# A change to a kernel

A Trainium2 kernel in raw Bass. Each change is traced through the code before it is run; then its result is given, and at the end why.

## The kernel

This version passes the check below. Parts that the changes do not touch are left out, as marked.

~~~python
from collections import deque
from contextlib import ExitStack
import concourse.bass as bass
from concourse import mybir
import numpy as np
P = 128
B, S, D = 2, 1024, 256
TOK = B * S
KD = D // P
NT = S // P
TT = TOK // P
CH = 512
# ... lines 13 to 23 left out
EXPERTS = 8
# ... lines 25 to 63 left out
    def sb(name, shape, dt=F32):
        return ctx.enter_context(nc.sbuf_tensor(name, shape, dt))
# ... lines 66 to 108 left out
def norm_stats(nc, dve, step, x, stats, mv, n, parts=P):
# ... lines 110 to 114 left out
def norm_apply(nc, dve, step, out, x, mv, rstd, std, n, parts=P):
# ... lines 116 to 121 left out
def plan_cross(units):
# ... lines 123 to 196 left out
    ends = [(rings[i][0], rings[i][1], TT - CT + i) for i in range(3)] + [(0, None, TT - 1)]
# ... lines 198 to 201 left out
def cross16(nc, c, name, x_in, x_out, w, gate, ctx_t, mask=None, slots_out=None):
# ... lines 203 to 210 left out
    with ExitStack() as ctx:
        def sb(n, shape, dt=F32):
            return ctx.enter_context(nc.sbuf_tensor(f"{name}_{n}", shape, dt))
# ... lines 214 to 219 left out
        x, xn, xT = sb("x", [P, TT, D]), sb("xn", [P, 2, CT, D]), sb("xT", [P, KD, TOK])
# ... lines 221 to 236 left out
        names = ("c_loaded q_loaded k_loaded v_loaded o_loaded bias_loaded mask_loaded rows_set W_set bias_ready var_ready pool_step size_ready xn_ready job_psum "
# ... lines 238 to 268 left out
        def _(pool):
            step = Tally(pool, s["pool_step"])
# ... lines 271 to 281 left out
            def norm(n):
                mean, var = mv[:, n, :, 0], mv[:, n, :, 1]
                pool.wait_ge(s["var_ready"], n + 1)
# ... lines 285 to 290 left out
                pool.tensor_scalar(lean[:, n, :], lean[:, n, :], -1.0, None, ALU.mult).then_inc(s["size_ready"], 1)
# ... lines 292 to 427 left out
        def _(act):
            def normalise(n):
                act.wait_ge(s["size_ready"], n + 1)
# ... lines 431 to 435 left out
            def evacuate(ps, m, kind, at):
                act.wait_ge(s["job_psum"], m)
                if kind == "kc":
# ... lines 439 to 441 left out
                    for q in range(lo, hi):
                        ins = nc.scalar.activation(K[:, q, :], ps[:, (q - lo) * NK:(q - lo + 1) * NK], ACT.Identity, bias=bqk[:, 4 + q:5 + q])
                elif kind == "vc":
                    ins = nc.scalar.activation(V[0:SC, at[0], :], ps[0:SC, :], ACT.Copy)
                elif kind == "xt":
                    n, k = at
                    ins = nc.scalar.activation(xT[:, k, n * CH:(n + 1) * CH], ps, ACT.Copy)
                else:
# ... lines 450 to 453 left out
                    ins = nc.scalar.activation(Q[u % QS][:], ps, ACT.Identity, bias=bqk[:, q:q + 1], scale=0.25)
# ... lines 455 to 476 left out
        def _(dve):
            step, div = Tally(dve, s["dve_step"]), Tally(dve, s["div_step"])
            gate_col = c.gates[:, gate:gate + 1]
            def norm(n):
                dve.wait_ge(x_loaded[n], 16)
                if n:
                    dve.wait_ge(s["var_ready"], n)
# ... lines 484 to 488 left out
                ins.then_inc(s["var_ready"], 1)
# ... lines 490 to 655 left out
def self16(nc, c, name, x_in, x_out, w, ln):
# ... lines 657 to 667 left out
    with ExitStack() as ctx:
        def sb(n, shape, dt=F32):
            return ctx.enter_context(nc.sbuf_tensor(f"{name}_{n}", shape, dt))
# ... lines 671 to 676 left out
        x, xn, xT = sb("x", [P, TT, D]), sb("xn", [P, 2, CT, D]), sb("xT", [P, KD, TOK])
# ... lines 678 to 692 left out
        names = ("ln_loaded q_loaded k_loaded v_loaded o_loaded bias_loaded rows_set bias_ready var_ready pool_step size_ready xn_act xn_pool x1_ready job_psum "
# ... lines 694 to 722 left out
        def _(pool):
            step = Tally(pool, s["pool_step"])
# ... lines 725 to 727 left out
            def norm(n):
                mean, var = mv[:, n, :, 0], mv[:, n, :, 1]
                pool.wait_ge(s["var_ready"], n + 1)
# ... lines 731 to 736 left out
                pool.tensor_scalar(lean[:, n, :], lean[:, n, :], -1.0, None, ALU.mult).then_inc(s["size_ready"], 1)
                if n >= 2:
                    pool.wait_ge(s["size_ready"], n + 1)
# ... lines 740 to 750 left out
            def first_norm(n):
                mean, var = mv[:, n, :, 0], mv[:, n, :, 1]
                if n < 2:
                    pool.wait_ge(s["xn_act"], n + 1)
# ... lines 755 to 792 left out
        def _(pe):
            def turn_x(out, n, k):
                if n < 2:
                    pe.wait_ge(s["xn_act"], n + 1)
# ... lines 797 to 899 left out
        def _(act):
            def normalise(n):
                act.wait_ge(s["size_ready"], n + 1)
                for t in range(CT):
                    ins = nc.scalar.activation(xn[:, n, t, :], x[:, n * CT + t, :], ACT.Identity, scale=size[:, n, t:t + 1], bias=lean[:, n, t:t + 1])
                ins.then_inc(s["xn_act"], 1)
            def evacuate(ps, m, kind, at):
                act.wait_ge(s["job_psum"], m)
                if kind == "xt":
# ... lines 909 to 911 left out
                    ins = nc.scalar.activation(xT[:, k, n * CH:(n + 1) * CH], ps, ACT.Identity, bias=lnw[:, k, 1:2], scale=lnw[:, k, 0:1])
                elif kind == "v":
                    b, t, n = at
                    act.wait_ge(s["rows_set"], 3 if b == 0 else 5)
                    ins = nc.scalar.activation(V[:, b, t:t + n, :].rearrange("p t (h d) -> p (t h) d", d=32)[:, :, 0:16],
                                               ps[:, 0:n * D].rearrange("p (h d) -> p h d", d=16), ACT.Copy)
                else:
                    g, lo, wide = at
                    q = g % QUADS
                    if kind == "q":
                        if g == 0:
                            act.wait_ge(s["bias_ready"], 1)
                        ins = nc.scalar.activation(Q[g % 2][:, lo:lo + wide], ps[:, 0:wide], ACT.Identity, bias=bqk[:, q:q + 1], scale=0.25)
                    else:
                        ins = nc.scalar.activation(K[g % 2][:, lo:lo + wide], ps[:, 0:wide], ACT.Identity, bias=bqk[:, 4 + q:5 + q])
# ... lines 927 to 948 left out
        def _(dve):
            step, div = Tally(dve, s["dve_step"]), Tally(dve, s["div_step"])
            def norm(n):
                dve.wait_ge(x_loaded[n], 16)
                if n:
                    dve.wait_ge(s["var_ready"], n)
# ... lines 955 to 959 left out
                ins.then_inc(s["var_ready"], 1)
# ... lines 961 to 995 left out
            def add_out(out, dves, n, b, t):
                tile = x[:, b * NT + t, :]
                dve.wait_ge(s["out_psum"], n)
                dve.wait_ge(s["x1_ready"], TT if b else NT)
# ... lines 1000 to 1029 left out
        for at, k, after in waiting[:n]:
# ... lines 1031 to 1129 left out
def cross64(nc, c, name, x_in, x_out, w_qkv, w_o, gate, ctx_in, mask, mask_t, ln, rms=None, out_ln=None, out_b=None):
# ... lines 1131 to 1146 left out
    with ExitStack() as ctx:
        def sb(n, shape, dt=F32):
            return ctx.enter_context(nc.sbuf_tensor(f"{name}_{n}", shape, dt))
        x, lT = sb("x", [P, TT, D]), sb("lT", [P, KD, TOK])
# ... lines 1151 to 1154 left out
        acc = sb("acc", [P, TT, D])
# ... lines 1156 to 1193 left out
        names = ("c_loaded ln_loaded rest_loaded mask_loaded rows_set mrow_ready gates_ready w_loaded0 w_loaded1 cx_ready "
                 "cvar_ready csize_ready var_ready size_ready pool_step xn_ready proj_done slot_done0 slot_done1 q_ready k_ready kc_ready qb_ready kb_ready kcb_ready "
# ... lines 1196 to 1237 left out
        def _(pool):
# ... lines 1239 to 1246 left out
            step = Tally(pool, s["pool_step"])
# ... lines 1248 to 1256 left out
            def norm(n):
                pool.wait_ge(s["var_ready"], n + 1)
# ... lines 1259 to 1262 left out
                lean_out(lean[:, n, :], mv[:, n, :, 0], size[:, n, :]).then_inc(s["size_ready"], 1)
# ... lines 1264 to 1475 left out
        def _(act):
            act.wait_ge(s["rows_set"], rows_total)
            def normalise(n):
                if n >= 2:
                    act.wait_ge(s["proj_done"], projected["xt", n - 2])
                act.wait_ge(s["size_ready"], n + 1)
# ... lines 1482 to 1498 left out
            def evacuate(kind, m, at):
                ps, i = s2[m % 2], at % 2
                act.wait_ge(s["proj_done"], projected[kind, at])
                if rms is not None and kind in ("q", "k", "c"):
                    j = "qkc".index(kind)
                    cols = slice(0, SC) if kind == "c" else slice(0, S)
                    nc.scalar.activation(raw_in[j][:, cols], ps[:, cols], ACT.Copy)
                    ins = nc.scalar.activation(sq[j][:, cols], ps[:, cols], ACT.Square, scale=0.125)
                    if kind == "c":
                        ins = nc.scalar.activation(V[i][0:SC, NT, :], ps[0:SC, CH:CH + P], ACT.Copy)
                elif kind == "q":
                    nc.scalar.activation(Q[i][:], ps, ACT.Copy, scale=0.125).then_inc(s["q_ready"], 1)
                    ins = nc.scalar.activation(Qb[i][:], ps, ACT.Copy, scale=0.125)
                elif kind == "k":
                    nc.scalar.activation(K[i][:, 0:S], ps, ACT.Copy).then_inc(s["k_ready"], 1)
                    ins = nc.scalar.activation(Kb[i][:, 0:S], ps, ACT.Copy)
                elif kind == "c":
                    nc.scalar.activation(K[i][:, S:n_keys], ps[:, 0:SC], ACT.Copy).then_inc(s["kc_ready"], 1)
                    nc.scalar.activation(Kb[i][:, S:n_keys], ps[:, 0:SC], ACT.Copy).then_inc(s["kcb_ready"], 1)
                    ins = nc.scalar.activation(V[i][0:SC, NT, :], ps[0:SC, CH:CH + P], ACT.Copy)
                else:
                    ins = nc.scalar.activation(V[i][:, 0:NT, :].rearrange("p t d -> p (t d)"), ps, ACT.Copy)
# ... lines 1521 to 1578 left out
        def _(dve):
# ... lines 1580 to 1604 left out
            def norm(n):
                dve.wait_ge(x_loaded[n], 16)
                if n:
                    dve.wait_ge(s["var_ready"], n)
# ... lines 1609 to 1613 left out
                ins.then_inc(s["var_ready"], 1)
# ... lines 1615 to 1777 left out
def ffn0(nc, c, name, x_in, x_out, gate, io):
# ... lines 1779 to 1788 left out
    with ExitStack() as ctx:
        def sb(n, shape, dt=F32):
            return ctx.enter_context(nc.sbuf_tensor(f"{name}_{n}", shape, dt))
        x, xn, xT = sb("x", [P, TT, D]), sb("xn", [P, TT, D]), sb("xT", [P, KD, TOK])
# ... lines 1793 to 1800 left out
        yl, yh = [sb(f"yl{i}", [P, CT, D]) for i in range(2)], sb("yh", [P, TT, D])
        work, dots = sb("work", [P, CT, D]), sb("dots", [P, TT])
# ... lines 1803 to 1806 left out
        t_col, e_col = sb("t_col", [P, TT]), sb("e_col", [P, TT])
        earlier, later, junk = sb("earlier", [P, P]), sb("later", [P, P]), sb("junk", [P, S + 2 * P])
        counts, above, weight = sb("counts", [P, TT, 4]), sb("above", [P, TT]), sb("weight", [P, TT])
# ... lines 1810 to 1813 left out
        names = ("gam_loaded tok_loaded w1_loaded w2_loaded b1_loaded b2_loaded w1_scaled rest_set var_ready pool_step size_ready xn_ready turned xT_ready "
                 "dot_step dot_ready best_ready best_psum peak_ready spread_ready spread_psum all_ready shifted_ready ex_ready "
# ... lines 1816 to 1843 left out
        def _(pool):
            step = Tally(pool, s["pool_step"])
# ... lines 1846 to 1848 left out
            def norm(n):
                var = mv[:, n, :, 1]
                pool.wait_ge(s["var_ready"], n + 1)
# ... lines 1852 to 1858 left out
                pool.tensor_scalar(lean[:, n, :], lean[:, n, :], -1.0, None, ALU.mult).then_inc(s["size_ready"], 1)
# ... lines 1860 to 1862 left out
                pool.tensor_tensor(ratio[:, n, :], ratio[:, n, :], floor[:, n, :], ALU.mult).then_inc(s["size_ready"], 1)
# ... lines 1864 to 1910 left out
        def _(pe):
            def turn(n):
                pe.wait_ge(s["xn_ready"], n + 1)
                if n >= 2:
                    pe.wait_ge(s["xT_ready"], n - 1)
# ... lines 1916 to 1919 left out
            def hidden(n, i, k):
                g = n * H + i
                if k == 0:
                    if n == 0 and i == 0:
                        pe.wait_ge(s["w1_scaled"], 4)
                    if i == 0:
                        pe.wait_ge(s["xT_ready"], n + 1)
# ... lines 1927 to 1950 left out
            def best_rows():
                pe.wait_ge(s["best_ready"], 1)
                pe.wait_ge(s["xT_ready"], NC - 1)
# ... lines 1954 to 1960 left out
            def turn_rows():
                pe.wait_ge(s["t_ready"], 1)
                pe.wait_ge(s["xT_ready"], NC)
                for t in range(TT):
# ... lines 1965 to 1987 left out
        def _(act):
            def normalise(n):
                act.wait_ge(s["size_ready"], 2 * n + 1)
# ... lines 1991 to 1993 left out
            def keep_x(n):
# ... lines 1995 to 1997 left out
                ins.then_inc(s["xT_ready"], 1)
# ... lines 1999 to 2014 left out
            def centre(j):
# ... lines 2016 to 2020 left out
                nc.scalar.activation(ex[:], shifted[:], ACT.Exp).then_inc(s["ex_ready"], 1)
# ... lines 2022 to 2043 left out
        def _(dve):
            step, dot_step, centre_step, rank_step = [Tally(dve, s[n]) for n in ("dve_step", "dot_step", "centre_step", "rank_step")]
            step.add(nc.vector.memset(score[:, :, NT], float(np.log(np.float32(S)))))
            def norm(n):
                dve.wait_ge(x_loaded[n], 16)
                if n:
                    dve.wait_ge(s["var_ready"], n)
# ... lines 2051 to 2055 left out
                ins.then_inc(s["var_ready"], 1)
            def dot(n):
# ... lines 2058 to 2066 left out
                dve.wait_ge(s["size_ready"], 2 * n + 2)
# ... lines 2068 to 2098 left out
            def add_round(j, i, n):
                if i == 0:
                    dve.wait_ge(s["ex_ready"], j + 1)
# ... lines 2102 to 2199 left out
def ffn1(nc, c, name, x_in, x_out, gate, io):
# ... lines 2201 to 2208 left out
    with ExitStack() as ctx:
        def sb(n, shape, dt=F32):
            return ctx.enter_context(nc.sbuf_tensor(f"{name}_{n}", shape, dt))
        x, xn, xq = sb("x", [P, TT, D]), sb("xn", [P, 2, CT, D]), sb("xq", [P, KD, TOK], BF16)
        stats, mv, power = sb("stats", [P, CT, 6]), sb("mv", [P, NC, CT, 2]), sb("power", [P, CT])
        size, lean = sb("size", [P, NC, CT]), sb("lean", [P, NC, CT])
        top, scale, step_size = sb("top", [P, CT]), sb("scale", [P, CT]), sb("step_size", [P, TT])
# ... lines 2216 to 2226 left out
        def ps(n, shape):
            return ctx.enter_context(nc.psum_tensor(f"{name}_{n}", shape, F32))
        up, mixed, rows, misc = [ps(n, [P, 2, 512]) for n in ("up", "mixed", "rows", "misc")]
        names = ("w1_loaded w2_loaded conv_loaded var_ready pool_step size_ready xn_ready quant_step quant_ready turned xq_ready part_ready total_psum mean_ready "
                 "tern_step w1_rounded w2_rounded w1_ready w2_ready taps_ready edges_set step_psum row_ready up_psum h_ready conv_psum tap_done silu_done mag_ready big_done big_psum inv_step shifts_set shifted floored "
# ... lines 2232 to 2256 left out
        def _(pool):
            step = Tally(pool, s["pool_step"])
# ... lines 2259 to 2261 left out
            for i in range(2):
                pool.memset(h[i][:, 0:1], 0.0).then_inc(s["edges_set"], 1)
                pool.memset(h[i][:, S + 1:S + 2], 0.0).then_inc(s["edges_set"], 1)
            step.wait()
            def norm(n):
                mean_x, var = mv[:, n, :, 0], mv[:, n, :, 1]
                pool.wait_ge(s["var_ready"], n + 1)
# ... lines 2269 to 2274 left out
                pool.tensor_scalar(lean[:, n, :], lean[:, n, :], -1.0, None, ALU.mult).then_inc(s["size_ready"], 1)
# ... lines 2276 to 2393 left out
        def _(act):
            def normalise(n):
                act.wait_ge(s["size_ready"], n + 1)
# ... lines 2397 to 2454 left out
        def _(dve):
            step, quant_step, tern_step, inv_step, round_step, x_step = [Tally(dve, s[n]) for n in
                                                                        ("dve_step", "quant_step", "tern_step", "inv_step", "round_step", "x_step")]
            def norm(n):
                dve.wait_ge(x_loaded[n], 16)
                if n:
                    dve.wait_ge(s["var_ready"], n)
# ... lines 2462 to 2466 left out
                ins.then_inc(s["var_ready"], 1)
# ... lines 2468 to 2496 left out
            def spread(g, half):
                b = g // MH
                i, at = 2 * g + half, half * CH
                if i == 0:
                    dve.wait_ge(s["edges_set"], 4)
# ... lines 2502 to 2534 left out
                    return
                dve.wait_ge(s["mag_ready"], g + 1)
                if m > 1:
                    dve.wait_ge(s["big_done"], b * (MH - 1) + m - 1)
                nc.vector.tensor_tensor(big[b][:], big[b][:], mag[:, m % 2, :], ALU.max).then_inc(s["big_done"], 1)
            def rounded(b, m):
                a, n = act_out[(b * MH + m) % KEEP], b * MH + m
                if m == 0:
                    dve.wait_ge(s["rows_psum"], b + 1)
                dve.wait_ge(s["silu_done"], 2 * n + 2)
                dve.wait_ge(s["mag_ready"], n + 1)
                round_step.add(nc.vector.tensor_tensor(a[:], a[:], inverse_rows[b][:].rearrange("p a n -> p (a n)"), ALU.mult))
                round_step.wait()
                nc.vector.tensor_scalar(a[:], a[:], ROUND, ROUND + 127.0, ALU.add, ALU.min).then_inc(s["shifted"], 1)
            def add_out(b):
                inv_step.wait()
                for t in range(NT):
                    dve.wait_ge(s["out_psum"], b * NT + t + 1)
                    tile = x[:, b * NT + t, :]
                    nc.vector.scalar_tensor_tensor(tile, out_of(b, t), back[:, b, t:t + 1], tile, ALU.mult, ALU.add).then_inc(s["x_added"], 1)
            for e in plan:
                if e[0] == "stats":
                    norm(e[1])
                elif e[0] == "quant":
                    quantise(e[1])
                elif e[0] == "sum":
                    add_weights(e[1])
                elif e[0] == "weights":
                    ternary(e[1])
                elif e[0] == "up":
                    spread(*e[1:])
                elif e[0] == "conv":
                    last_tap(*e[1:])
                elif e[0] == "max":
                    largest(e[1])
                elif e[0] == "inv":
                    inverse(e[1])
                elif e[0] == "round":
                    rounded(*e[1:])
                elif e[0] in ("out", "end"):
                    add_out(e[1])
def moe(nc, c, name, x_in, x_out, gate, top, io, w, ln=None, base=None):
    E = EXPERTS
    DH = w["gate"].shape[1] // KD
    MH = DH // P
    ST = SLOTS // P
    TILES = slot_tiles(top)
    assert TILES % 2 == 1
    up = "up" in w
    n_w = 3 if up else 2
    HID = 4
    FAR = float(2 * TILES * SLOTS)
    slots_in, slots_out = io["slots_in"][0:TILES * SLOTS, :], io["slots_out"][0:TILES * SLOTS, :]
    with ExitStack() as ctx:
        def sb(n, shape, dt=F32):
            return ctx.enter_context(nc.sbuf_tensor(f"{name}_{n}", shape, dt))
        def ps(n, shape):
            return ctx.enter_context(nc.psum_tensor(f"{name}_{n}", shape, F32))
        x, xn, xT = sb("x", [P, TT, D]), sb("xn", [P, TT, D]), sb("xT", [P, KD, TOK])
        stats, mv, power = sb("stats", [P, CT, 6]), sb("mv", [P, NC, CT, 2]), sb("power", [P, CT])
        size, lean = sb("size", [P, NC, CT]), sb("lean", [P, NC, CT])
        wr, br = sb("wr", [P, KD, E]), sb("br", [P, E])
        tile_no, part_no = sb("tile_no", [P, TILES]), sb("part_no", [P, 1])
        lg, rank = sb("lg", [P, TT, E]), sb("rank", [P, TT, E])
        cmp_ = sb("cmp", [P, E, NT, E])
        sel, slot, wt = sb("sel", [P, TT, E]), sb("slot", [P, TT, E]), sb("wt", [P, TT, E])
        lead, total = sb("lead", [P, TT]), sb("total", [P, TT])
        tiles_of_e, ends = sb("tiles_of_e", [P, E]), [sb(f"ends{i}", [P, E // 2 + E]) for i in range(2)]
        run = [sb(f"run{i}", [P, NT + TT, E]) for i in range(2)]
        passed_e = sb("passed_e", [P, TILES, E])
        expert = sb("expert", [P, TILES])
        expert_row = sb("expert_row", [P, TILES], U32)
        row_now = [sb(f"row_now{i}", [P, 1], U32) for i in range(2)]
        at, at_row = sb("at", [P, top, TT]), sb("at_row", [P, top, TT], U32)
        share = sb("share", [P, top, TT])
        weight_names = ("gate", "up", "down") if up else ("gate", "down")
        wb = [{n: sb(f"{n}{i}", [P, w[n].shape[1]]) for n in weight_names} for i in range(2)]
        xg = [sb(f"xg{i}", [P, ST, D]) for i in range(2)]
        xgT = [sb(f"xgT{i}", [P, KD, SLOTS]) for i in range(2)]
        hh = sb("hh", [P, MH, SLOTS])
# ... lines 2615 to 2620 stand in the diff
            lnw = sb("lnw", [P, KD, 2])
# ... lines 2622 to 2631 stand in the diff
        s = {n: c.semaphore(f"{name}_{n}") for n in names}
        gathered = [[c.semaphore(f"{name}_gathered{j}{n}") for n in range(NC)] for j in range(top)]
        x_loaded = [c.semaphore(f"{name}_x_loaded{n}") for n in range(NC)]
        consts = [(wr, io[f"{name}_wr"].rearrange("(k p) e -> p k e", p=P)), (br, row_tile(io[f"{name}_br"], P)),
                  (tile_no, row_tile(io["tile_numbers"][0:TILES], P)), (part_no, io["part_numbers"])]
        if ln is not None:
            consts.append((lnw, ln))
        n_cst = 16 * len(consts)
        block = ctx.enter_context(nc.Block())
        @block.sync
        def _(sp):
            def load_x(n):
                sp.dma_start(x[:, n * CT:(n + 1) * CT, :], tiles_of(x_in, n * CH, CT)).then_inc(x_loaded[n], 16)
            load_x(0)
            load_x(1)
            for dst, src in consts:
                sp.dma_start(dst[:], src).then_inc(s["r_loaded"], 16)
            load_x(2)
            load_x(3)
            if base is not None:
                sp.dma_start(base_sb[:], tiles_of(base, 0, TT)).then_inc(s["base_loaded"], 16)
            def load(first, i):
                sp.dma_start(xg[i][:], slots_in[bass.ds(first, SLOTS), :].rearrange("(t p) d -> p t d", p=P)).then_inc(s[f"xg_loaded{i}"], 16)
            def store(first, i):
                sp.dma_start(slots_out[bass.ds(first, SLOTS), :].rearrange("(t p) d -> p t d", p=P), y[i][:]).then_inc(s[f"y_stored{i}"], 16)
            sp.wait_ge(s["scattered0"], 16 * TT)
            load(0, 0)
            if top > 1:
                sp.wait_ge(s["scattered1"], 16 * TT)
            load(SLOTS, 1)
            with sp.Fori(0, (TILES - 3) // 2) as r:
                for i in range(2):
                    v = r * 2 + i
                    ahead, here = sp.snap(v * SLOTS + 2 * SLOTS), sp.snap(v * SLOTS)
                    sp.wait_ge(s["turned"], v + 1)
                    load(ahead, i)
                    sp.wait_ge(s["y_ready"], v + 3)
                    store(here, i)
            for v in range(TILES - 3, TILES):
                if v + 2 < TILES:
                    sp.wait_ge(s["turned"], v + 1)
                    load((v + 2) * SLOTS, v % 2)
                sp.wait_ge(s["y_ready"], v + 3)
                store(v * SLOTS, v % 2)
            for n in range(NC):
                sp.wait_ge(s["out_ready"], n + 1)
                sp.dma_start(tiles_of(x_out, n * CH, CT), x[:, n * CT:(n + 1) * CT, :]).then_inc(s["stored"], 16)
            sp.wait_ge(s["stored"], 16 * NC)
        @block.gpsimd
        def _(pool):
            def fetch(v, i):
                nc.gpsimd.tensor_copy(row_now[i][:], expert_row[:, bass.ds(v, 1)]).then_inc(s["row_taken"], 1)
                pause(pool, s["row_taken"], v + 1, s["pool_passed"])
# ... lines 2685 to 2690 stand in the diff
            pool_step = Tally(pool, s["pool_step"])
            pool_step.add(pool.memset(power[:], -0.5))
            pool_step.wait()
            for n in range(NC):
                pool.wait_ge(s["var_ready"], n + 1)
                pool_step.add(pool.tensor_scalar(size[:, n, :], mv[:, n, :, 1], EPS, None, ALU.add))
                pool_step.wait()
                pool_step.add(pool.tensor_tensor(size[:, n, :], size[:, n, :], power[:], ALU.pow))
                pool_step.wait()
                pool_step.add(pool.tensor_tensor(lean[:, n, :], mv[:, n, :, 0], size[:, n, :], ALU.mult))
                pool_step.wait()
                pool.tensor_scalar(lean[:, n, :], lean[:, n, :], -1.0, None, ALU.mult).then_inc(s["size_ready"], 1)
            pool.wait_ge(s["rows_ready"], 1)
            fetch(0, 0)
            pool.wait_ge(c.cleared, 16)
# ... lines 2706 to 2711 stand in the diff
                for t in range(TT):
                    pool.indirect_dma_start(slots_in, bass.IndirectOffsetOnAxis(at_row[:, 1, t:t + 1], 0), xn[:, t, :], None).then_inc(s["scattered1"], 16)
            with pool.Fori(0, (TILES - 3) // 2) as r:
                for i in range(2):
                    v = r * 2 + i
                    pause(pool, s["down_done"], v + 1, s["pool_passed"])
                    fetch(v + 2, i)
            pool.wait_ge(s["down_done"], TILES - 2)
            fetch(TILES - 1, 0)
            if top > 1:
                pool.wait_ge(s["y_stored0"], 16 * (TILES // 2 + 1))
                pool.wait_ge(s["y_stored1"], 16 * (TILES // 2 + 1))
                for t in range(TT):
                    pool.indirect_dma_start(yg[:, t, 0, :], None, slots_out[0:(TILES - 1) * SLOTS, :],
                                            bass.IndirectOffsetOnAxis(at_row[:, 0, t:t + 1], 0)).then_inc(gathered[0][t // CT], 16)
            pool.wait_ge(s["y_stored0"], 16 * (TILES // 2 + 2))
            pool.wait_ge(s["y_stored1"], 16 * (TILES // 2 + 1))
            for t in range(TT):
                pool.indirect_dma_start(yg[:, t, top - 1, :], None, slots_out,
                                        bass.IndirectOffsetOnAxis(at_row[:, top - 1, t:t + 1], 0)).then_inc(gathered[top - 1][t // CT], 16)
        @block.tensor
        def _(pe):
            def turn_chunk(n):
                pe.wait_ge(s["xn_act"], n + 1)
                pe.wait_ge(s["xn_dve"], n + 1)
                if n >= 2:
                    pe.wait_ge(s["xT_ready"], n - 1)
                for k in range(KD):
                    for t in range(CT):
                        at_col = (2 * (n % 2) + k) * CH + t * P
                        last = nc.tensor.transpose(flat_hid[:, at_col:at_col + P], xn[:, n * CT + t, k * P:(k + 1) * P], c.ident[:])
                last.then_inc(s["chunk_turned"], 1)
            def logits(n):
                if n == 0:
                    pe.wait_ge(s["r_loaded"], n_cst)
                if n == NC - 1:
                    pe.wait_ge(s["lg_ready"], 1)
                pe.wait_ge(s["xT_ready"], n + 1)
                for t in range(CT):
                    for k in range(KD):
# ... lines 2752 to 2759 stand in the diff
            pe.wait_ge(s["sel_ready"], 2)
            flat = sel[:].rearrange("p t e -> p (t e)")
            nc.tensor.matmul(routed[:, 1, :], c.ones[:], flat, start=True, stop=True)
            nc.tensor.matmul(routed[:, 0, :], c.earlier[:], flat, start=True, stop=True).then_inc(s["rank_psum"], 1)
            def turn_tile(i):
                for k in range(KD):
                    for t in range(ST):
                        last = nc.tensor.transpose(turn[:, k, t * P:(t + 1) * P], xg[i][:, t, k * P:(k + 1) * P], c.ident[:])
                last.then_inc(s["turned"], 1)
            def tile(v, i, r, more):
                pe.wait_ge(s["xgt_ready"], v * KD + KD)
                pause(pe, s[f"w_loaded{i}"], r * 16 * n_w + 16 * n_w, s["pe_passed"])
                for m in range(MH):
                    pe.wait_ge(s["h_ready"], v * MH + m + 1)
                    for j in range(n_w - 1):
                        for k in range(KD):
                            col = k * DH + m * P
                            last = nc.tensor.matmul(hid[:, m % HID, j, :], wb[i][weight_names[j]][:, col:col + P], xgT[i][:, k, :],
                                                    start=k == 0, stop=k == KD - 1)
                    last.then_inc(s["hid_ready"], 1)
                if more:
                    pause(pe, s[f"xg_loaded{1 - i}"], (r + i) * 16 + 16, s["pe_passed"])
                    turn_tile(1 - i)
                pe.wait_ge(s["y_ready"], v + 1)
                for t in range(ST):
                    for k in range(MH):
                        if t == 0:
                            pe.wait_ge(s["h_ready"], v * MH + HID + k + 1)
# ... lines 2788 to 2793 stand in the diff
                for i in range(2):
                    tile(r * 2 + i, i, r, True)
            tile(TILES - 1, 0, TILES // 2, False)
        @block.scalar
        def _(act):
            def normalise(n):
                act.wait_ge(s["size_ready"], n + 1)
                for t in range(n * CT, n * CT + 2):
                    ins = nc.scalar.activation(xn[:, t, :], x[:, t, :], ACT.Identity, scale=size[:, n, t % CT:t % CT + 1], bias=lean[:, n, t % CT:t % CT + 1])
                ins.then_inc(s["xn_act"], 1)
            def keep_x(n):
                if n == 0:
                    act.wait_ge(s["r_loaded"], n_cst)
                act.wait_ge(s["chunk_turned"], n + 1)
                for k in range(KD):
                    to, at_col = xT[:, k, n * CH:(n + 1) * CH], (2 * (n % 2) + k) * CH
                    if ln is None:
                        ins = nc.scalar.activation(to, flat_hid[:, at_col:at_col + CH], ACT.Copy)
                    else:
                        ins = nc.scalar.activation(to, flat_hid[:, at_col:at_col + CH], ACT.Identity, scale=lnw[:, k, 0:1], bias=lnw[:, k, 1:2])
                ins.then_inc(s["xT_ready"], 1)
            normalise(0)
            for n in range(NC):
                if n + 1 < NC:
                    normalise(n + 1)
                keep_x(n)
            if top > 1:
                act.wait_ge(s["shift_ready"], 2)
                nc.scalar.activation(wt[:], wt[:], ACT.Exp).then_inc(s["ex_ready"], 1)
            def spread(v, i):
                act.wait_ge(s["turned"], v + 1)
                for k in range(KD):
                    if ln is None:
                        ins = nc.scalar.activation(xgT[i][:, k, :], turn[:, k, :], ACT.Copy)
                    else:
                        ins = nc.scalar.activation(xgT[i][:, k, :], turn[:, k, :], ACT.Identity, scale=lnw[:, k, 0:1], bias=lnw[:, k, 1:2])
                    ins.then_inc(s["xgt_ready"], 1)
            def tile(v, i, more):
                for m in range(MH):
                    act.wait_ge(s["hid_ready"], v * MH + m + 1)
                    if up:
                        if m >= 2:
                            act.wait_ge(s["h_ready"], v * MH + HID + m - 1)
                        nc.scalar.activation(sg[:, m % 2, :], hid[:, m % HID, 0, :], ACT.Silu).then_inc(s["silu_done"], 1)
                    else:
                        nc.scalar.activation(hh[:, m, :], hid[:, m % HID, 0, :], ACT.Gelu_apprx_tanh).then_inc(s["h_ready"], 1)
                if more:
                    spread(v + 1, 1 - i)
            spread(0, 0)
            with act.Fori(0, TILES // 2) as r:
                for i in range(2):
                    tile(r * 2 + i, i, True)
            tile(TILES - 1, 0, False)
        @block.vector
        def _(dve):
            step = Tally(dve, s["step"])
            dve.sem_inc(s["h_ready"], HID)
            dve.sem_inc(s["y_ready"], 2)
            for i in range(2):
                dve.sem_inc(s[f"y_stored{i}"], 16)
            def norm(n):
                dve.wait_ge(x_loaded[n], 16)
                if n:
                    dve.wait_ge(s["var_ready"], n)
                for t in range(CT):
                    step.add(nc.vector.bn_stats(stats[:, t, :], x[:, n * CT + t, :]))
                step.wait()
                for t in range(CT):
                    ins = nc.vector.bn_aggr(mv[:, n, t, :], stats[:, t, :])
                ins.then_inc(s["var_ready"], 1)
            def normalise(n):
                dve.wait_ge(s["size_ready"], n + 1)
                for t in range(n * CT + 2, (n + 1) * CT):
                    ins = nc.vector.tensor_scalar(xn[:, t, :], x[:, t, :], size[:, n, t % CT:t % CT + 1], lean[:, n, t % CT:t % CT + 1], ALU.mult, ALU.add)
                ins.then_inc(s["xn_dve"], 1)
            def add_bias(n):
                if n == 0:
                    dve.wait_ge(s["r_loaded"], n_cst)
                dve.wait_ge(s["lg_psum"], n + 1)
                nc.vector.tensor_tensor(lg[:, n * CT:(n + 1) * CT, :], lg_ps[n][:, 0:CT * E].rearrange("p (t e) -> p t e", e=E),
                                        br[:].unsqueeze(1).broadcast_to([P, CT, E]), ALU.add).then_inc(s["lg_ready"], 1)
            def choose(h):
                part = slice(h * NT, (h + 1) * NT)
                here = lg[:, part, :]
                dve.wait_ge(s["lg_ready"], 2 * h + 2)
                for f in range(E):
                    n, one = f + 1, lg[:, part, f:f + 1]
                    step.add(nc.vector.tensor_tensor(cmp_[:, f, :, 0:n], one.broadcast_to([P, NT, n]), here[:, :, 0:n], ALU.is_gt))
                    if n < E:
                        step.add(nc.vector.tensor_tensor(cmp_[:, f, :, n:E], one.broadcast_to([P, NT, E - n]), here[:, :, n:E], ALU.is_ge))
# ... lines 2884 to 2888 left out
                nc.vector.tensor_scalar(sel[:, part, :], rank[:, part, :], top - 0.5, None, ALU.is_lt).then_inc(s["sel_ready"], 1)
                if top > 1:
                    nc.vector.tensor_tensor(wt[:, part, :], here, lead[:, part].unsqueeze(2).broadcast_to([P, NT, E]), ALU.subtract).then_inc(s["shift_ready"], 1)
# ... lines 2892 to 2905 left out
            dve.wait_ge(s["sel_ready"], 2)
            step.add(nc.vector.tensor_scalar(rank[:], sel[:], -FAR, FAR, ALU.mult, ALU.add))
            dve.wait_ge(s["edges_set"], 4)
            dve.wait_ge(s["rank_psum"], 1)
            step.add(nc.vector.tensor_copy(run[0][:, NT:, :], routed[:, 1, :].rearrange("p (t e) -> p t e", e=E)))
            for i in range(4):
                d = 1 << i
                step.wait()
                step.add(nc.vector.tensor_tensor(run[1 - i % 2][:, NT:, :], run[i % 2][:, NT:, :], run[i % 2][:, NT - d:NT + TT - d, :], ALU.add))
            step.wait()
            step.add(nc.vector.tensor_scalar(tiles_of_e[:], run[0][:, NT + TT - 1, :], 1.0 / SLOTS, (SLOTS - 0.5) / SLOTS - 0.5, ALU.mult, ALU.add))
            step.add(nc.vector.tensor_tensor(slot[:], routed[:, 0, :].rearrange("p (t e) -> p t e", e=E), run[0][:, NT - 1:NT + TT - 1, :], ALU.add))
            step.wait()
            step.add(nc.vector.tensor_scalar(ends[0][:, E // 2:], tiles_of_e[:], ROUND, -ROUND, ALU.add, ALU.add))
            for i in range(3):
                d = 1 << i
                step.wait()
                step.add(nc.vector.tensor_tensor(ends[1 - i % 2][:, E // 2:], ends[i % 2][:, E // 2:], ends[i % 2][:, E // 2 - d:E // 2 + E - d], ALU.add))
            step.wait()
            step.add(nc.vector.tensor_tensor(passed_e[:, :, 0:E - 1], tile_no[:].unsqueeze(2).broadcast_to([P, TILES, E - 1]),
                                             ends[1][:, E // 2:E // 2 + E - 1].unsqueeze(1).broadcast_to([P, TILES, E - 1]), ALU.is_ge))
            step.add(nc.vector.scalar_tensor_tensor(slot[:], ends[1][:, E // 2 - 1:E // 2 + E - 1].unsqueeze(1).broadcast_to([P, TT, E]), float(SLOTS), slot[:], ALU.mult, ALU.add))
            step.wait()
            step.add(nc.vector.tensor_reduce(expert[:], passed_e[:, :, 0:E - 1], AX.X, ALU.add))
# ... lines 2930 to 2936 left out
            if top > 1:
                dve.wait_ge(s["shift_ready"], 2)
# ... lines 2939 to 2943 left out
            if top > 1:
                dve.wait_ge(s["ex_ready"], 1)
# ... lines 2946 to 2953 left out
                step.add(nc.vector.tensor_tensor(wt[:], wt[:], total[:].unsqueeze(2).broadcast_to([P, TT, E]), ALU.mult))
                for j in range(top):
                    step.wait()
                    step.add(nc.vector.tensor_tensor(lg[:], slot[:], at[:, j, :].unsqueeze(2).broadcast_to([P, TT, E]), ALU.is_equal))
# ... lines 2958 to 2974 left out
            if base is not None:
                dve.wait_ge(s["base_loaded"], 16)
# ... lines 2977 to 3040 left out
def program(nc, io):
    with ExitStack() as ctx:
        c = setup(nc, ctx, io)
        io["scratch"] = nc.dram_tensor("scratch", (TT, P), F32, kind="Internal").ap()
# ... lines 3045 to 3112 left out
~~~

## The check

Each version is built for the chip and then run in the instruction-level simulator with its race detector on. The run must end, and the outputs must be finite and agree with the reference within bounds. A version can fail by a data race, a semaphore race, a deadlock, NaN or inf, wrong values, a read of memory that it has not written, or a refusal by the build. The simulator fills memory that was never written with NaN and refuses most reads of bytes that still belong to an earlier tile.

## Change 1, to the kernel above

~~~diff
--- before.py
+++ after.py
@@ -2615,6 +2615,7 @@
         sg = sb("sg", [P, 2, SLOTS])
         y = [sb(f"y{i}", [P, ST, D]) for i in range(2)]
         yg = sb("yg", [P, TT, top, D])
+        zero_w, zero_x, mark = sb("zero_w", [P, P], BF16), sb("zero_x", [P, CH], BF16), sb("mark", [P, 1])
         if base is not None:
             base_sb = sb("base", [P, TT, D])
         if ln is not None:
@@ -2622,10 +2623,10 @@
         hid = ps("hid", [P, HID, 2, SLOTS])
         turn = ps("turn", [P, KD, SLOTS])
         out_ps = [ps(f"out{i}", [P, ST, D]) for i in range(2)]
-        routed = ps("routed", [P, 2, TT * E])
+        routed = ps("routed", [P, 4, TT * E])
         flat_hid = hid[:].rearrange("p a b n -> p (a b n)")
         lg_ps = [o[:].rearrange("p a n -> p (a n)") for o in (turn, *out_ps, turn)]
-        names = ("r_loaded base_loaded edges_set pool_step var_ready size_ready xn_act xn_dve chunk_turned xT_ready lg_psum lg_ready step shift_ready ex_ready sel_ready rank_psum "
+        names = ("r_loaded base_loaded zeros_set half_issued edges_set pool_step var_ready size_ready xn_act xn_dve chunk_turned xT_ready lg_psum lg_ready step shift_ready ex_ready sel_ready rank_psum "
                  "rows_ready row_taken slots_ready scattered0 scattered1 "
                  "w_loaded0 w_loaded1 xg_loaded0 xg_loaded1 turned xgt_ready hid_ready silu_done h_ready down_done y_ready "
                  "y_stored0 y_stored1 share_ready added out_ready stored pe_passed pool_passed").split()
@@ -2685,6 +2686,8 @@
                 for n in weight_names:
                     pool.indirect_dma_start(wb[i][n][:], None, w[n],
                                             bass.IndirectOffsetOnAxis(row_now[i][:], 0)).then_inc(s[f"w_loaded{i}"], 16)
+            pool.memset(zero_w[:], 0.0).then_inc(s["zeros_set"], 1)
+            pool.memset(zero_x[:], 0.0).then_inc(s["zeros_set"], 1)
             for i in range(2):
                 pool.memset(run[i][:, 0:NT, :], 0.0).then_inc(s["edges_set"], 1)
                 pool.memset(ends[i][:, 0:E // 2], 0.0).then_inc(s["edges_set"], 1)
@@ -2706,6 +2709,8 @@
             pool.wait_ge(s["slots_ready"], 1)
             for t in range(TT):
                 pool.indirect_dma_start(slots_in, bass.IndirectOffsetOnAxis(at_row[:, 0, t:t + 1], 0), xn[:, t, :], None).then_inc(s["scattered0"], 16)
+                if t == TT // 2:
+                    pool.memset(mark[:], 0.0).then_inc(s["half_issued"], 1)
             fetch(1, 1)
             if top > 1:
                 pool.wait_ge(s["slots_ready"], 2)
@@ -2752,8 +2757,14 @@
                         last = nc.tensor.matmul(lg_ps[n][:, t * E:(t + 1) * E], xT[:, k, (n * CT + t) * P:(n * CT + t + 1) * P], wr[:, k, :],
                                                 start=k == 0, stop=k == KD - 1)
                 last.then_inc(s["lg_psum"], 1)
+            def keep_busy(n):
+                for _ in range(n):
+                    nc.tensor.matmul(routed[:].rearrange("p a n -> p (a n)"), zero_w[:], zero_x[:], start=True, stop=True)
+            pe.wait_ge(s["zeros_set"], 2)
+            keep_busy(16)
             turn_chunk(0)
             for n in range(NC):
+                keep_busy(6)
                 if n + 1 < NC:
                     turn_chunk(n + 1)
                 logits(n)
@@ -2788,6 +2799,8 @@
                         last = nc.tensor.matmul(out_ps[i][:, t, :], hh[:, k, t * P:(t + 1) * P], wb[i]["down"][:, k * D:(k + 1) * D],
                                                 start=k == 0, stop=k == MH - 1)
                 last.then_inc(s["down_done"], 1)
+            pe.wait_ge(s["half_issued"], 1)
+            keep_busy(36)
             pe.wait_ge(s["xg_loaded0"], 16)
             turn_tile(0)
             with pe.Fori(0, TILES // 2) as r:
~~~

### Trace

1. The diff, in order.
 - Buffers: adds `zero_w` [128,128] BF16, `zero_x` [128,512] BF16 and `mark` [128,1] in SBUF.
 - `routed` grows from [P,2,128] to [P,4,128] fp32, 1 KiB to 2 KiB of PSUM.
 - Names: adds `zeros_set` and `half_issued`.
 - Pool: two memsets with `zeros_set`; inside the `scattered0` loop at `t == TT // 2`, a memset of `mark` with `half_issued`.
 - PE: defines `keep_busy(n)`, waits `zeros_set` 2, issues 16, then 6 before each of the four chunk trips.
 - PE: after `tile` is defined, waits `half_issued` 1 and issues 36 before the wait on `xg_loaded0`.

2. PSUM space. Does the larger `routed` fit? SLOTS is not printed, but `flat_hid` is addressed up to (2*1+1)*512+512 = 2048 columns and holds 4*2*SLOTS, so SLOTS is at least 256. At 384, `hid` is 12 KiB, `turn` 3 KiB and the two `out` tensors 6 KiB, already above 16 KiB, so SLOTS is 256. The sum is then `hid` 8192 + `turn` 2048 + two `out` 4096 + `routed` 2048 = 16384 bytes, exactly 8 banks. Does `setup` hold any PSUM? `ffn1` takes `up, mixed, rows, misc`, four times 2*512*4 = 16384 bytes, under the same `c`, so nothing else can be held there. `routed` starts at byte 14336, the start of bank 7.

3. SBUF growth is 256 + 1024 + 4 bytes per partition. The weight widths are not printed, so a total cannot be formed. The visible large items are x, xn and xT at 16 KiB each, yg at most 32 KiB for top 2, base 16 KiB, and weights of unseen width. The growth is small against that.

4. Operands of the new matmul. Stationary `zero_w[:]` is 128x128 BF16, moving `zero_x[:]` is 128x512 BF16, and the output is `routed[:].rearrange("p a n -> p (a n)")`, 4*128 = 512 fp32 in one bank. The Trainium skill's PSUM page limits a matmul output to one bank, 512 fp32 columns. This one meets that limit exactly and does not cross from bank 7. Both inputs have one dtype. The memsets by GpSimd target SBUF only.

5. Who writes the zeros before PE reads them? `pool.memset(zero_w[:], 0.0).then_inc(s["zeros_set"], 1)` and the same for `zero_x` bring the count to 2. PE's first added line is `pe.wait_ge(s["zeros_set"], 2)`. Could one memset supply both counts? Each gives 1 and nothing else increments it, so 2 requires both completions. No later instruction writes either buffer, which covers the 36 later reads too.

6. Early bursts: 16 matmuls, then 6 for each n = 0, 1, 2, 3. They write bank 7 only. At n=0, ACT evacuates `flat_hid`, banks 0-3, while PE fills bank 7. At n=1 and n=3, DVE reads `lg_ps[n]`, which is `out_ps[0]` or `turn`, again other banks. Does any open accumulation sit in bank 7? `logits` accumulates in `turn` and `out_ps` with `start=k == 0`; its bits live in other banks, and each `keep_busy` call stands outside the k loop. No reader of `routed` exists before `rank_psum`.

7. Rank matmuls after the fourth burst. PE waits `sel_ready` 2, then writes `routed[:, 1, :]` and `routed[:, 0, :]`, each with `start=True, stop=True`. Is stale data from the zero matmul added in? With start the product overwrites, and the data is zero besides. The second start clears flags of the bank but not the data of half 1. The earlier zero writes come from the same engine, and the PSUM page has matmuls start and complete in program order, so a zero cannot land after a rank value.

8. The 36 late matmuls overwrite all of `routed`. Are DVE's reads over? DVE waits `rank_psum` 1, copies `routed[:, 1, :]` into `run[0]`, then adds `routed[:, 0, :]` into `slot`. Both go through `step.add`, with `step.wait()` after each group. The first read is closed by the `step.wait()` at i=0 of the scan, the second by the `step.wait()` ahead of the `ends[0]` scan.

9. The chain from there to PE: the scatter indices `at_row[:, 0, ...]` come from `slot`. Pool waits `slots_ready` 1 before the loop, runs t = 0..7, issues t=8, then `pool.memset(mark[:], 0.0).then_inc(s["half_issued"], 1)`. PE waits that count. So a memset issued after `slots_ready` follows both PSUM reads. Whether the scatter DMAs have completed is irrelevant: the wait guards only bank 7. The increment line of `slots_ready` is left out, but the printed steps it must follow, up to the slot values, already include the waits of step 8.

10. Could another read of `routed` stand in left-out DVE lines, 2930-2953 or after 2958? Neither shown consumer suggests one, and those lines cannot be judged.

11. Deadlock question. PE stands at `half_issued` while Pool needs `rows_ready`, `row_taken`, `c.cleared` and `slots_ready`. `rows_ready` and `slots_ready` come from DVE work whose PE input is `rank_psum`, issued before the new wait. `fetch(0, 0)` pauses only on Pool's own copy. `ex_ready` is ACT's after `shift_ready`. Nothing there waits for `turned`, `hid_ready` or `down_done`. SP can load `xg` without PE. After the burst, PE meets `xg_loaded0` 16 as earlier. The condition t == 8 is met exactly once for TT = 16.

12. Neighbours on Pool. `mark` is never read and is a separate buffer, so the indirect DMAs beside it share no bytes. The zero memsets stand before the `edges_set` memsets and need no input; `edges_set` still reaches 4. Counts of `scattered0` stay 16*16.

13. Semaphores. `zeros_set` and `half_issued` have one incrementing engine and one waiter each, with no clear inside the block. The listed names now make 43, plus 4 `x_loaded` and at most 8 `gathered`: 55 for this layer. How `c.semaphore` recycles names is left out. For one layer, 55 is below the 256 on the core, of which some are reserved.

14. Start of the block. PE now writes bank 7 earlier than its first transposes. Could an earlier layer still read that bank? Separation across blocks is not printed; an earlier layer's output stores follow its PSUM reads, and x of this layer is loaded from those outputs, but the zero burst does not wait for x. It relies on the `nc.Block()` boundary, as Pool's immediate memset of `power` does for reused SBUF. No printed line shows a hazard.

15. Weighing. The riskiest access is the late burst over `routed` against DVE's two reads, closed by `pe.wait_ge(s["half_issued"], 1)` through Pool's `slots_ready` wait. PSUM fills to exactly 16384 bytes and fits. No value consumed later changes. The remaining doubt lies in left-out lines: another reader of `routed`, the block boundary, and semaphore recycling. The forecast is a pass.

Verdict before the run: it passes the check (chance of passing: 88 in 100).

### Result

The version passed the check. It also gave the right result on a Trainium2 chip.

## Why change 1 passed

A near version failed with a semaphore race:

~~~text
SemaphoreRace: PE (I-15400) waits for semaphore $122 l2f_scattered0 >= 160, which can be met by Pool (I-15000) (incremented it to 16), Pool (I-15003) (incremented it to 32), Pool (I-15006) (incremented it to 48), Pool (I-15009) (incremented it to 64), Pool (I-15012) (incremented it to 80), Pool (I-15015) (incremented it to 96), Pool (I-15018) (incremented it to 112), Pool (I-15021) (incremented it to 128), Pool (I-15024) (incremented it to 144), Pool (I-15027) (incremented it to 160) and also by Pool (I-15018) (incremented it to 112), Pool (I-15021) (incremented it to 128), Pool (I-15024) (incremented it to 144), Pool (I-15027) (incremented it to 160), Pool (I-15030) (incremented it to 176), [cut]
~~~

From that version to this one:

~~~diff
--- before.py
+++ after.py
@@ -2616,5 +2616,5 @@
         y = [sb(f"y{i}", [P, ST, D]) for i in range(2)]
         yg = sb("yg", [P, TT, top, D])
-        zero_w, zero_x = sb("zero_w", [P, P], BF16), sb("zero_x", [P, CH], BF16)
+        zero_w, zero_x, mark = sb("zero_w", [P, P], BF16), sb("zero_x", [P, CH], BF16), sb("mark", [P, 1])
         if base is not None:
             base_sb = sb("base", [P, TT, D])
@@ -2627,5 +2627,5 @@
         flat_hid = hid[:].rearrange("p a b n -> p (a b n)")
         lg_ps = [o[:].rearrange("p a n -> p (a n)") for o in (turn, *out_ps, turn)]
-        names = ("r_loaded base_loaded zeros_set edges_set pool_step var_ready size_ready xn_act xn_dve chunk_turned xT_ready lg_psum lg_ready step shift_ready ex_ready sel_ready rank_psum "
+        names = ("r_loaded base_loaded zeros_set half_issued edges_set pool_step var_ready size_ready xn_act xn_dve chunk_turned xT_ready lg_psum lg_ready step shift_ready ex_ready sel_ready rank_psum "
                  "rows_ready row_taken slots_ready scattered0 scattered1 "
                  "w_loaded0 w_loaded1 xg_loaded0 xg_loaded1 turned xgt_ready hid_ready silu_done h_ready down_done y_ready "
@@ -2710,4 +2710,6 @@
             for t in range(TT):
                 pool.indirect_dma_start(slots_in, bass.IndirectOffsetOnAxis(at_row[:, 0, t:t + 1], 0), xn[:, t, :], None).then_inc(s["scattered0"], 16)
+                if t == TT // 2:
+                    pool.memset(mark[:], 0.0).then_inc(s["half_issued"], 1)
             fetch(1, 1)
             if top > 1:
@@ -2798,6 +2800,6 @@
                                                 start=k == 0, stop=k == MH - 1)
                 last.then_inc(s["down_done"], 1)
-            pe.wait_ge(s["scattered0"], 16 * 10)
-            keep_busy(40)
+            pe.wait_ge(s["half_issued"], 1)
+            keep_busy(36)
             pe.wait_ge(s["xg_loaded0"], 16)
             turn_tile(0)
~~~

The delicate place is the PE wait ahead of the last burst. It must keep 36 matmuls off `routed` until DVE has read it, and a semaphore must do so with only one possible set of increments.

The near version used `pe.wait_ge(s["scattered0"], 16 * 10)`. Pool issues 16 scatters there, each adding 16 when its data has landed, with no completion wait between them. The message shows the wait for 160 met by the ten from I-15000 to I-15027, and also by a set that includes I-15030. The deciding rule is the one behind the message: among equal DMA increments in flight on one semaphore, one that the wait did not count must be ordered after the wait or after the increments that it counted. The Trainium skill's DMA page gives the ground, since DMA completion is not FIFO and a shared semaphore can fill from a later DMA.

Here `if t == TT // 2` runs once, at t = 8, and `pool.memset(mark[:], 0.0).then_inc(s["half_issued"], 1)` is the only increment, so the wait for 1 has one source. The memset follows Pool's wait on `slots_ready`, behind both DVE reads of `routed`. `sp.wait_ge(s["scattered0"], 16 * TT)` remains sound, because 256 needs all 16 scatters.

The trace in hindsight. The forecast was right. Step 11 decided the semaphore question: t == 8 is met once, with step 13 adding that `half_issued` has one incrementing engine. Steps 8 and 9 closed the overwrite of `routed`.

Recounted: PSUM 8192 + 2048 + 4096 + 2048 = 16384 bytes; 43 names, 55 semaphores with `x_loaded` and `gathered`. Step 9 inferred the place of `slots_ready`, whose increment is left out; steps 3, 10 and 14 also met left-out lines. The clean run settles those doubts for this version: space, a further reader of `routed`, and the block boundary.

To carry over. When a wait is added only to pace an engine partway through a run of DMAs in flight on one semaphore, check whether different completions can reach its threshold. A single compute increment issued at that point, on its own semaphore, has one source, but it marks issue and not that the DMAs have landed.
